# A change to a kernel

A Trainium2 kernel in raw Bass. Each change is traced through the code before it is run; then its result is given, and at the end why.

## The inputs

The reference program's inputs, by name, type and shape:

~~~text
x: float32 [4, 512, 512]
fside_BxS2xS2_0: float32 [4, 512, 512]
ctx_1024: float32 [4, 512, 256]
g_xattn: float32 [1]
g_ffn: float32 [1]
L0_ffn_gate_kernel: float32 [512, 8]
L0_ffn_wi_0: float32 [8, 512, 512]
L0_ffn_wi_1: float32 [8, 512, 512]
L0_ffn_wo: float32 [8, 512, 512]
~~~

## The kernel

This version passes the check below. Parts that the changes do not touch are left out, as marked.

~~~python
import concourse.bass as bass
from concourse import mybir
from concourse.alu_op_type import AluOpType as ALU
from contextlib import ExitStack
F32, BF16, F16 = mybir.dt.float32, mybir.dt.bfloat16, mybir.dt.float16
I32, U32 = mybir.dt.int32, mybir.dt.uint32
ACT = mybir.ActivationFunctionType
AX = mybir.AxisListType
P = 128
B, T, D = 4, 512, 512
I = 256
E, M, TOPK = 8, 512, 2
TJ = T // P
DC, IC, MC = D // P, I // P, M // P
NT = B * TJ
SLOT_TILES = B * T * TOPK // P + E - 1
IDX_COLS = SLOT_TILES + 3
ROW = D + E
EPS_Q, QMAX, EPS_LN = 1e-6, 127.0, 1e-5
MAGIC = 1.5 * 2.0 ** 23
KC = 3 * DC
KW = KC * M
RING = 4
SPLIT_SCALE = 2.0 ** 8
H_TOP = 2.0 ** 12
def program(nc, x, guw, dw, g_xattn, g_ffn, gate_kernel, wi_0, wi_1, wo, out):
    rows = nc.dram_tensor("token_rows", [B * T, ROW], F32, kind="Internal").ap()
    x_v = x.rearrange("b (j p) d -> b p j d", p=P)
    guw_v = guw.rearrange("b (r p) d -> b p r d", p=P)
    dw_v = dw.rearrange("b (r p) i -> b p r i", p=P)
    out_rows = out.rearrange("b t d -> (b t) d")
    out_v = out_rows.rearrange("(n p) d -> p n d", p=P)
    rows_v = rows.rearrange("(n p) c -> p n c", p=P)
    expert_v = [w.rearrange("e (c p) n -> e p c n", p=P) for w in (wi_0, wi_1, wo)]
    ctx = ExitStack()
    with ctx:
        def sb(name, shape, dt):
            return ctx.enter_context(nc.sbuf_tensor(name, shape, dt))
        def pb(name):
            return ctx.enter_context(nc.psum_tensor(name, [P, 512], F32))
        experts = sb("experts", [P, E, KC, 2, M], F16)
        flat = experts[:].rearrange("p e k h n -> p (e k h n)").bitcast(F32)
        LATE = 3
        cursor = [(E - LATE) * KW]
        def early(words):
            at = cursor[0]
            cursor[0] += words
            assert cursor[0] <= E * KW
            return flat[:, at:at + words]
        X1 = early(TJ * D).rearrange("p (j d) -> p j d", d=D)
        W1 = early(TJ * D).rearrange("p (r d) -> p r d", d=D)
        w1qT = early(DC * T // 2).bitcast(BF16).rearrange("p (c o) -> p c o", c=DC)
        xqT = early(DC * T // 2).bitcast(BF16).rearrange("p (c t) -> p c t", c=DC)
        T1 = early(8 * D).rearrange("p (k d) -> p k d", d=D)
        FREED = (cursor[0] - (E - LATE) * KW) // M
        XR = early(TJ * D).rearrange("p (j d) -> p j d", d=D)
        t2_words = early(8 * I)
        T2 = t2_words.rearrange("p (k i) -> p k i", i=I)
        XN2 = t2_words.rearrange("p (j d) -> p j d", d=D)
        A = early(TJ * I).rearrange("p (j i) -> p j i", i=I)
        W2 = early(TJ * I).rearrange("p (r i) -> p r i", i=I)
        xn2T = early(DC * T).rearrange("p (c t) -> p c t", c=DC)
        quantised = xn2T.rearrange("p c t -> p (c t)").bitcast(BF16)
        w2qT = quantised[:, 0:IC * T].rearrange("p (c o) -> p c o", c=IC)
        aqT = quantised[:, IC * T:2 * IC * T].rearrange("p (c t) -> p c t", c=IC)
        REGION = 3328
        region = sb("region", [P, REGION], F32)
        def part(at, words):
            assert at + words <= REGION
            return region[:, at:at + words]
# ... lines 71 to 74 left out
        OT = part(1792, 2 * D).rearrange("p (s d) -> p s d", s=2)
        logits_e = part(2816, T)
        onehot_b = part(0, 8 * P).bitcast(F16).rearrange("p (s n b) -> p s n b", s=2, b=P)
        onehot_u = part(0, E * P).bitcast(F16).rearrange("p (n b) -> p n b", b=P)
        onehot_a = part(8 * P, NT * IDX_COLS).bitcast(F16).rearrange("p (n a) -> p n a", a=IDX_COLS)
        RT = 8 * P + NT * IDX_COLS
        rt = [part(RT + P * k, P).rearrange("p (e n) -> p e n", e=E) for k in range(7)]
        slot_xy = part(RT + 2 * P, 6 * NT).rearrange("p (k n) -> p k n", k=3)
        slot_i = part(RT + 5 * P, 6 * NT).bitcast(I32).rearrange("p (k n) -> p k n", k=3)
        mask16 = part(RT + 7 * P, P // 2).bitcast(BF16).rearrange("p (n e) -> p n e", e=E)
        slot_work = part(RT + 3 * P, IDX_COLS * E).rearrange("p (n e) -> p n e", e=E)
        G = part(0, 2 * ROW).rearrange("p (s c) -> p s c", s=2)
        YS = part(2 * ROW, D)
        cwm = part(2 * ROW + D, E)
        cw_tile, hmax, hcap, hinv, cwy = (part(2 * ROW + D + E + k, 1) for k in range(5))
        ring = sb("ring", [P, RING, M], F32)
        XT = ring[:, 0, :].bitcast(F16).rearrange("p (h c s) -> p h c s", h=2, c=DC)
        HT = ring[:, 1, :].bitcast(F16).rearrange("p (h c s) -> p h c s", h=2, c=MC)
        SIL, HH = ring[:, 2, :], ring[:, 3, :]
        ident = sb("ident", [P, P], F32)
        upper = sb("upper", [P, P], BF16)
        ones = sb("ones", [P, P], BF16)
        gate_sb = sb("gate_sb", [P, DC, E], F32)
        bst = sb("bst", [P, 2, TJ, 6], F32)
        mv = sb("mv", [P, 2, TJ, 2], F32)
        var_eps = sb("var_eps", [P, 2, TJ], F32)
        sd = sb("sd", [P, 2, TJ], F32)
        rstd = sb("rstd", [P, 2, TJ], F32)
        shift = sb("shift", [P, 2, TJ], F32)
        amax = sb("amax", [P, 2, 2, 4], F32)
        amax_c = sb("amax_c", [P, 2, 2, 4], F32)
        amax_r = sb("amax_r", [P, 2, 4], F32)
        ratio = sb("ratio", [P, 2, 4], F32)
        smooth = sb("smooth", [P, 2, 2, 4], F32)
        rowmax = sb("rowmax", [P, 2, 2, 4], F32)
        qscale = sb("qscale", [P, 2, 2, 4], F32)
        qinv = sb("qinv", [P, 2, 2, 4], F32)
        gates = sb("gates", [P, 2], F32)
        tanh_g = sb("tanh_g", [P, 2], F32)
        logits = sb("logits", [P, TJ, E], F32)
        top = sb("top", [P, NT, 8], F32)
        choice = sb("choice", [P, NT, TOPK], F32)
        row_top = sb("row_top", [P, TJ, 8], F32)
        row_top_i = sb("row_top_i", [P, TJ, 8], U32)
        n_e = sb("n_e", [P, 4, E], F32)
        n_i = sb("n_i", [P, 2, E], I32)
        iota_e = sb("iota_e", [P, E], F32)
        spare_e = sb("spare_e", [P, E], F32)
        token16 = sb("token16", [P, 2], F16)
        iota_b = sb("iota_b", [P, P], F32)
        iota_p = sb("iota_p", [P, 1], F32)
        tidx = sb("tidx", [P, NT], F32)
        tm = sb("tm", [P, 5, IDX_COLS], F32)
        slot_expert = sb("slot_expert", [P, IDX_COLS], I32)
        slot_token = sb("slot_token", [P, IDX_COLS], I32)
        slot_onehot = sb("slot_onehot", [P, IDX_COLS, E], F32)
        idx_gather = sb("idx_gather", [P, 2], I32)
        idx_scatter = sb("idx_scatter", [P, 1], I32)
        TV = [pb(f"TV{k}") for k in range(2)]
        TA = [pb(f"TA{k}") for k in range(2)]
        RB = [pb(f"RB{k}") for k in range(2)]
        AC = [pb(f"AC{k}") for k in range(2)]
        counts = dict(
            x1_in=(1, 0), w1_in=(1, 0), w2_in=(0, 1), xr_in=(0, 1), x_out_done=(0, 1), rows_done=(0, 1),
            var1_ready=(1, 0), sd1_ready=(1, 0), norm1_ready=(1, 0), xn1_ready=(TJ, 0),
            var2_ready=(0, 1), sd2_ready=(0, 1), norm2_ready=(0, 1), xn2_ready=(0, TJ),
            tv_full=(2 * DC, 2 * IC), tv_free=(2 * DC, 2 * IC),
            ta_full=(2 * DC, 2 * IC + TJ), ta_free=(2 * DC, 2 * IC + TJ), ac_full=(TJ, TJ), ac_free=(TJ, TJ),
            ratio1_ready=(1, 0), root1_ready=(1, 0), smooth1_ready=(1, 0),
            ratio2_ready=(0, 1), root2_ready=(0, 1), smooth2_ready=(0, 1),
            s1_row_full=(1, 0), s1_row_ready=(1, 0), inv1_full=(1, 0), rows2_full=(0, 1), s2_row_ready=(0, 1),
            w1_scaled=(TJ, 0), w2_scaled=(0, TJ), qx_ready=(1, 0), qw1_ready=(1, 0), qa_ready=(0, 1), qw2_ready=(0, 1),
            magic1_ready=(8, 0), magic2_ready=(0, 8), scale1_full=(1, 0), scale1_ready=(1, 0),
            scale2_full=(0, 1), scale2_ready=(0, 1), silu_ready=(TJ, 0), a_ready=(TJ, 0),
            x2_ready=(0, TJ), logits_full=(0, 1), logits_sb=(0, 1), logits_t_full=(0, 1),
            high_ready=(KC, 0), low_ready=(KC, 0),
        )
        names = """ident_zero consts_ready gates_in gate_in experts_split tanh_ready w_out_done v_chain v_passed pe_passed
            exp_ready diff_ready cw_row_ready mask_ready counts_full onehot_ready
            onehot_u_ready spare_full onehot_used slots_ready p_chain p_passed
            weight_taken xT_full xT_high xT_low h0_full h1_full sil_ready hh_ready
            h_scaled hT_full hT_high hT_low y_full ys_ready ys_free cw_ready scattered""".split()
        S = {n: ctx.enter_context(nc.semaphore(n)) for n in list(counts) + names}
        gathered = [ctx.enter_context(nc.semaphore(f"gathered{s}")) for s in range(2)]
        chunk_in = [ctx.enter_context(nc.semaphore(f"chunk_in{k}")) for k in range(RING)]
        block = ctx.enter_context(nc.Block())
        DMA_UNIT = {n: 16 for n in ("x1_in", "w1_in", "w2_in", "xr_in", "x_out_done", "rows_done")}
        class Values:
            def __init__(self):
                self.step, self.past = None, 0
            def enter(self, step, past):
                self.step, self.past = step, past
            def at(self, name, n):
                first, second = counts[name]
                unit = DMA_UNIT.get(name, 1)
                if self.past == 0:
                    return unit * n
                if self.past == B:
                    return unit * (first + (B - 1) * (first + second) + n)
                return self.step * (unit * (first + second)) + unit * (first + n)
        def steps(engine, body, values):
            values.enter(None, 0)
            body(0, None)
            with engine.Fori(0, B - 1) as b:
                values.enter(b, 1)
                body(b + 1, b)
            values.enter(None, B)
            body(None, B - 1)
        def cols(ap, n):
            return ap.unsqueeze(2).to_broadcast([P, ap.shape[1], n])
        expert_chunk = [[expert_v[k // DC][:, :, k % DC, :]] for k in range(KC)]
        @block.sync
        def _(sp):
            def chunk(e, k):
                sp.dma_start(ring[:, k % RING, :],
                             expert_v[k // DC][bass.ds(e, 1), :, k % DC, :].rearrange("a p n -> (a p) n")
                             ).then_inc(chunk_in[k % RING], 16)
            for k in range(RING):
                chunk(0, k)
            for k in range(RING, KC):
                sp.wait_ge(S["low_ready"], k - RING + 1)
                chunk(0, k)
            with sp.Fori(1, E) as e:
                for k in range(KC):
                    sp.wait_ge(S["low_ready"], e * KC + k - RING + 1)
                    chunk(e, k)
        def high_part(act, e, k):
            act.wait_ge(chunk_in[k % RING], e * (16 * KC // RING) + 16 * (k // RING + 1))
            nc.scalar.activation(experts[:, bass.ds(e, 1), k, 0, :].rearrange("p a n -> p (a n)"), ring[:, k % RING, :],
                                 ACT.Copy, scale=SPLIT_SCALE)
            nc.scalar.activation(ring[:, k % RING, :], ring[:, k % RING, :], ACT.Copy,
                                 scale=SPLIT_SCALE).then_inc(S["high_ready"], 1)
        def low_part(pool, e, k):
            pool.wait_ge(S["high_ready"], e * KC + k + 1)
            at = experts[:, bass.ds(e, 1), k, :, :].rearrange("p a h n -> p (a h) n")
            nc.gpsimd.tensor_tensor(at[:, 1, :], ring[:, k % RING, :], at[:, 0, :],
                                    ALU.subtract).then_inc(S["low_ready"], 1)
        def split_turns(emit, engine, e, chunks, done=0):
            done, chunks = [done], done + chunks
            def some(n):
                for _ in range(min(n, chunks - done[0])):
                    emit(engine, e + done[0] // KC, done[0] % KC)
                    done[0] += 1
            return some
        def split_share(first, second):
            if second is None:
                return 0, 2 * KC
            return (B + 1, FREED) if first is None else (first + 1, KC)
        @block.vector
        def _(dve):
            V = nc.vector
            values = Values()
            chain = [0, 0]
            CHAIN = (12, 16)
            counts["v_chain"] = CHAIN
            def link(ins):
                chain[0] += 1
                ins.then_inc(S["v_chain"], 1)
                dve.wait_ge(S["v_chain"], values.at("v_chain", chain[0]))
            def gap():
                dve.sem_inc(S["v_passed"], 1)
            dve.sem_inc(S["tv_free"], 2)
            dve.sem_inc(S["ac_free"], 2)
            def body(first, second):
                chain[0] = 0
                at = values.at
                two = second is not None
                one = first is not None
                ac = [0]
                def statistics(h, tile_of, ready):
                    gap()
                    for j in range(TJ):
                        last = V.bn_stats(bst[:, h, j, :], tile_of(j))
                    link(last)
                    gap()
                    for j in range(TJ):
                        last = V.bn_aggr(mv[:, h, j, :], bst[:, h, j, :])
                    link(last)
                    V.tensor_scalar(var_eps[:, h, :], mv[:, h, :, 1], EPS_LN, None, ALU.add).then_inc(S[ready], 1)
                def normaliser(h, sd_ready, ready):
                    dve.wait_ge(S[sd_ready], at(sd_ready, 1))
                    link(V.reciprocal(rstd[:, h, :], sd[:, h, :]))
                    V.scalar_tensor_tensor(shift[:, h, :], mv[:, h, :, 0], -1.0, rstd[:, h, :],
                                           ALU.mult, ALU.mult).then_inc(S[ready], 1)
                def column_maxima(h, which, n):
                    for c in range(n):
                        dve.wait_ge(S["tv_full"], at("tv_full", tv[0] + 1))
                        V.tensor_reduce(amax[:, h, which, c:c + 1], TV[tv[0] % 2][:], axis=AX.X,
                                        op=ALU.max, apply_absolute_value=True).then_inc(S["tv_free"], 1)
                        tv[0] += 1
                def smoothing_ratio(h, n, ready):
                    dve.wait_ge(S["tv_free"], 2 + at("tv_free", tv[0]))
                    link(V.tensor_scalar(amax_c[:, h, :, 0:n], amax[:, h, :, 0:n], EPS_Q, None, ALU.max))
                    link(V.reciprocal(amax_r[:, h, 0:n], amax_c[:, h, 0, 0:n]))
                    V.tensor_tensor(ratio[:, h, 0:n], amax_c[:, h, 1, 0:n], amax_r[:, h, 0:n],
                                    ALU.mult).then_inc(S[ready], 1)
                def smoothing(h, n, root_ready, ready):
                    dve.wait_ge(S[root_ready], at(root_ready, 1))
                    link(V.tensor_scalar(smooth[:, h, 0, 0:n], smooth[:, h, 0, 0:n], EPS_Q, None, ALU.max))
                    V.reciprocal(smooth[:, h, 1, 0:n], smooth[:, h, 0, 0:n]).then_inc(S[ready], 1)
                def row_scales(h, which, tiles, ready):
                    link(V.tensor_reduce(rowmax[:, h, which, :], tiles, axis=AX.X, op=ALU.max,
                                         apply_absolute_value=True))
                    link(V.tensor_scalar(qscale[:, h, which, :], rowmax[:, h, which, :], EPS_Q, 1.0 / QMAX,
                                         ALU.max, ALU.mult))
                    V.reciprocal(qinv[:, h, which, :], qscale[:, h, which, :]).then_inc(S[ready], 1)
# ... lines 281 to 333 left out
                if two:
# ... lines 335 to 346 left out
                    link(V.tensor_copy(choice[:, bass.ds(second * TJ, TJ), :], row_top_i[:, :, 0:2]))
                want = (CHAIN[0] if one else 0) + (CHAIN[1] if two else 0)
                assert chain[0] <= want, chain[0]
                if chain[0] < want:
# ... lines 351 to 353 left out
            dve.wait_ge(S["ac_free"], 2 + TJ * 2 * B)
            base = sum(CHAIN) * B
            chain[0] = 0
            def link(ins):
                chain[0] += 1
                ins.then_inc(S["v_chain"], 1)
                dve.wait_ge(S["v_chain"], base + chain[0])
            oh = [rt[k].rearrange("p e n -> p (e n)").rearrange("p (n e) -> p n e", e=E) for k in range(2)]
            diff, prob1, prob2, den = (tm[:, k, 0:NT] for k in (1, 2, 3, 4))
            iota_ne = iota_e[:].unsqueeze(1).to_broadcast([P, NT, E])
            V.tensor_tensor(diff, top[:, :, 1], top[:, :, 0], ALU.subtract).then_inc(S["diff_ready"], 1)
            V.tensor_tensor(oh[0], iota_ne, choice[:, :, 0:1].to_broadcast([P, NT, E]), ALU.is_equal)
            link(V.tensor_tensor(oh[1], iota_ne, choice[:, :, 1:2].to_broadcast([P, NT, E]), ALU.is_equal))
            V.tensor_tensor(mask16, oh[0], oh[1], ALU.add).then_inc(S["mask_ready"], 1)
            dve.wait_ge(S["mask_ready"], 1)
            fl = lambda ap: ap.rearrange("p e n -> p (e n)")
            dve.wait_ge(S["counts_full"], 1)
            within, total = RB[0][:, 0:P].rearrange("p (e n) -> p e n", e=E), RB[1][:, 0:P]
            tot, run, before, rank = rt[3], rt[4], rt[5], rt[6]
            V.tensor_copy(fl(tot), total)
            link(V.memset(fl(rank), 1.0))
            link(V.tensor_tensor_scan(fl(run), fl(rank), fl(tot), 0.0, ALU.mult, ALU.add))
            link(V.tensor_tensor(fl(before), fl(run), fl(tot), ALU.subtract))
            V.tensor_tensor(n_e[:, 0, :], run[:, :, NT - 1], before[:, :, 0], ALU.subtract)
            link(V.tensor_tensor(rank, before, before[:, :, 0:1].to_broadcast([P, E, NT]), ALU.subtract))
            link(V.tensor_tensor(rank, within, rank, ALU.add))
            aside = slot_work[:, 0:2 * E, 0].rearrange("p (e n) -> p e n", n=2)
            link(V.tensor_tensor(aside, tidx[:, 0:2].unsqueeze(1).to_broadcast([P, E, 2]), rank[:, :, 0:2], ALU.subtract))
            link(V.scalar_tensor_tensor(aside, mask16[:, 0:2, :].rearrange("p n e -> p e n"), float(B * T), aside,
                                        ALU.mult, ALU.add))
            V.tensor_tensor(onehot_u, iota_b[:].unsqueeze(1).to_broadcast([P, 2 * E, P]),
                            cols(aside.rearrange("p e n -> p (e n)"), P), ALU.is_equal).then_inc(S["onehot_u_ready"], 1)
            tiles_e, tiles_run = n_e[:, 1, :], n_e[:, 2, :]
            link(V.tensor_scalar(n_e[:, 1, :], n_e[:, 0, :], float(P - 1), None, ALU.add))
            V.memset(n_e[:, 3, :], 1.0)
            link(V.tensor_copy(n_i[:, 0, :], n_e[:, 1, :]))
            link(V.tensor_scalar(n_i[:, 1, :], n_i[:, 0, :], 7, None, ALU.arith_shift_right))
            link(V.tensor_copy(tiles_e, n_i[:, 1, :]))
            link(V.tensor_tensor_scan(tiles_run, n_e[:, 3, :], tiles_e, 0.0, ALU.mult, ALU.add))
            link(V.tensor_tensor(n_e[:, 3, :], tiles_run, tiles_e, ALU.subtract))
            link(V.scalar_tensor_tensor(rank, cols(n_e[:, 3, :], NT), float(P), rank, ALU.mult, ALU.add))
            for k in range(2):
                last = V.tensor_tensor(rt[3 + k].rearrange("p e n -> p (e n)").rearrange("p (n e) -> p n e", e=E), oh[k],
                                rank.rearrange("p e n -> p n e"), ALU.mult)
            link(last)
            slot_kn = slot_xy[:, 0, :]
            for k in range(2):
                last = V.tensor_reduce(slot_xy[:, 0, k * NT:(k + 1) * NT],
                                       rt[3 + k].rearrange("p e n -> p (e n)").rearrange("p (n e) -> p n e", e=E),
                                       axis=AX.X, op=ALU.add)
            link(last)
            link(V.tensor_copy(slot_i[:, 0, :], slot_kn))
            V.tensor_scalar(slot_i[:, 1, :], slot_i[:, 0, :], 7, None, ALU.arith_shift_right)
            link(V.tensor_scalar(slot_i[:, 2, :], slot_i[:, 0, :], P - 1, None, ALU.bitwise_and))
            link(V.tensor_copy(slot_xy[:, 1:3, :], slot_i[:, 1:3, :]))
            link(V.tensor_tensor(onehot_a, iota_b[:, 0:IDX_COLS].unsqueeze(1).to_broadcast([P, 2 * NT, IDX_COLS]),
                                 cols(slot_xy[:, 1, :], IDX_COLS), ALU.is_equal))
            for k in range(2):
                V.tensor_tensor(onehot_a[:, k * NT:(k + 1) * NT], onehot_a[:, k * NT:(k + 1) * NT],
                                cols(tidx[:], IDX_COLS), ALU.mult)
            dve.wait_ge(S["spare_full"], 1)
            for t in range(4):
                at = slice(t * 8, t * 8 + 8)
                if t >= 2:
                    dve.wait_ge(S["onehot_used"], t - 1)
                V.tensor_tensor(onehot_b[:, t % 2], iota_b[:].unsqueeze(1).to_broadcast([P, 8, P]),
                                cols(slot_xy[:, 2, at], P), ALU.is_equal).then_inc(S["onehot_ready"], 1)
            dve.wait_ge(S["exp_ready"], 1)
            link(V.tensor_scalar(den, prob2, 1.0, None, ALU.add))
            link(V.reciprocal(prob1, den))
            link(V.tensor_tensor(prob2, prob2, prob1, ALU.mult))
            link(V.tensor_scalar(tm[:, 2:4, 0:NT], tm[:, 2:4, 0:NT], tanh_g[:, 1:2], None, ALU.mult))
            V.tensor_tensor(oh[0], oh[0], cols(prob1, E), ALU.mult)
            link(V.tensor_tensor(oh[1], oh[1], cols(prob2, E), ALU.mult))
            V.tensor_tensor(top[:], oh[0], oh[1], ALU.add).then_inc(S["cw_row_ready"], 1)
            iota_s = iota_b[:, 0:IDX_COLS]
            expert_of, first_of, count_of, pad_of, is_pad = (tm[:, k, :] for k in range(5))
            passed, product = slot_onehot[:], slot_work
            link(V.tensor_tensor(passed, cols(iota_s, E), tiles_run.unsqueeze(1).to_broadcast([P, IDX_COLS, E]), ALU.is_ge))
            V.tensor_reduce(expert_of, passed, axis=AX.X, op=ALU.add)
            link(V.tensor_tensor(product, passed, tiles_e.unsqueeze(1).to_broadcast([P, IDX_COLS, E]), ALU.mult))
            link(V.tensor_reduce(first_of, product, axis=AX.X, op=ALU.add))
            V.tensor_scalar(slot_expert[:], expert_of, float(E - 1), None, ALU.min)
            link(V.tensor_tensor(slot_onehot[:], iota_e[:].unsqueeze(1).to_broadcast([P, IDX_COLS, E]),
                                 cols(expert_of, E), ALU.is_equal))
            link(V.tensor_tensor(product, slot_onehot[:], n_e[:, 0, :].unsqueeze(1).to_broadcast([P, IDX_COLS, E]), ALU.mult))
            link(V.tensor_reduce(count_of, product, axis=AX.X, op=ALU.add))
            few, spare = n_e[:, 3, :], spare_e[:]
            V.tensor_scalar(few, n_e[:, 0, :], float(P), None, ALU.is_lt)
            link(V.tensor_scalar(spare, RB[1][:, P:P + E], iota_p[:, 0:1], None, ALU.subtract))
            link(V.tensor_tensor(spare, spare, few, ALU.mult))
            V.tensor_tensor(first_of, iota_s, first_of, ALU.subtract)
            link(V.tensor_tensor(product, slot_onehot[:], spare.unsqueeze(1).to_broadcast([P, IDX_COLS, E]), ALU.mult))
            V.tensor_reduce(pad_of, product, axis=AX.X, op=ALU.add)
            link(V.tensor_scalar(first_of, first_of, float(P), iota_p[:, 0:1], ALU.mult, ALU.add))
            link(V.tensor_tensor(is_pad, first_of, count_of, ALU.is_ge))
            link(V.tensor_scalar(pad_of, pad_of, iota_p[:, 0:1], None, ALU.add))
            V.tensor_tensor(first_of, first_of, count_of, ALU.is_lt)
            link(V.tensor_tensor(pad_of, pad_of, is_pad, ALU.mult))
            dve.wait_ge(S["onehot_used"], 4)
            V.tensor_tensor(slot_token[:], RB[0][:, 0:IDX_COLS], pad_of, ALU.add).then_inc(S["slots_ready"], 1)
            link(V.tensor_tensor(slot_onehot[:], slot_onehot[:], cols(first_of, E), ALU.mult))
            def take_weights(at, s, turn):
                dve.wait_ge(gathered[s], turn * 16)
                V.tensor_tensor(cwm, G[:, s, D:ROW], slot_onehot[:, bass.ds(at, 1), :].rearrange("p a e -> p (a e)"),
                                ALU.mult).then_inc(S["weight_taken"], 1)
            def x_low(at):
                dve.wait_ge(S["xT_high"], at + 1)
                V.scalar_tensor_tensor(XT[:, 1].rearrange("p c s -> p (c s)"), TV[0][:], SPLIT_SCALE,
                                       XT[:, 0].rearrange("p c s -> p (c s)"), ALU.mult,
                                       ALU.subtract).then_inc(S["xT_low"], 1)
            def h_low(at):
                dve.wait_ge(S["hT_high"], at + 1)
                V.scalar_tensor_tensor(HT[:, 1].rearrange("p c s -> p (c s)"), TV[1][:], 1.0,
                                       HT[:, 0].rearrange("p c s -> p (c s)"), ALU.mult,
                                       ALU.subtract).then_inc(S["hT_low"], 1)
            def hidden(at):
                dve.wait_ge(S["sil_ready"], at + 1)
                dve.wait_ge(S["h1_full"], at + 1)
                V.tensor_tensor(HH, SIL, AC[1][:], ALU.mult).then_inc(S["hh_ready"], 1)
                dve.wait_ge(S["hh_ready"], at + 1)
                V.tensor_reduce(hmax, HH, axis=AX.X, op=ALU.max,
                                apply_absolute_value=True).then_inc(S["v_chain"], 1)
                dve.wait_ge(S["v_chain"], v0 + at * 3 + 1)
                V.tensor_scalar(hcap, hmax, 1e-30, 1.0 / H_TOP, ALU.max, ALU.mult).then_inc(S["v_chain"], 1)
                dve.wait_ge(S["v_chain"], v0 + at * 3 + 2)
                V.reciprocal(hinv, hcap).then_inc(S["v_chain"], 1)
                dve.wait_ge(S["v_chain"], v0 + at * 3 + 3)
                V.tensor_scalar(HH, HH, hinv, None, ALU.mult).then_inc(S["h_scaled"], 1)
            def output(n):
                dve.wait_ge(S["y_full"], n)
                dve.wait_ge(S["ys_free"], n)
                V.tensor_scalar(YS, RB[0][:], cwy, None, ALU.mult).then_inc(S["ys_ready"], 1)
            def weights(at):
                V.tensor_reduce(cw_tile, cwm, axis=AX.X, op=ALU.add).then_inc(S["cw_ready"], 1)
                dve.wait_ge(S["cw_ready"], at * 2 + 1)
                V.scalar_tensor_tensor(cwy, cw_tile, SPLIT_SCALE ** -3, hcap, ALU.mult,
                                       ALU.mult).then_inc(S["cw_ready"], 1)
            v0 = base + chain[0]
            take_weights(0, 0, 1)
            x_low(0)
            hidden(0)
            dve.wait_ge(S["weight_taken"], 1)
            weights(0)
# ... lines 498 to 514 left out
        def _(act):
            C = nc.scalar
            values = Values()
            def load(dst, src, row, sem):
                act.dma_start(dst, src[bass.ds(row, 1)].rearrange("a p j d -> (a p) j d")).then_inc(S[sem], 16)
            load(X1, x_v, 0, "x1_in")
            load(W1, guw_v, 0, "w1_in")
            act.dma_start(gates[:, 0:1], g_xattn.unsqueeze(0).to_broadcast([P, 1])).then_inc(S["gates_in"], 16)
            act.dma_start(gates[:, 1:2], g_ffn.unsqueeze(0).to_broadcast([P, 1])).then_inc(S["gates_in"], 16)
            act.dma_start(gate_sb[:], gate_kernel.rearrange("(c p) e -> p c e", p=P)).then_inc(S["gate_in"], 16)
            load(W2, dw_v, 0, "w2_in")
# ... lines 526 to 530 left out
            def body(first, second):
                at = values.at
                one, two = first is not None, second is not None
                ta = [0]
                high = split_turns(high_part, act, *split_share(first, second))
                def evacuate(dst, bias):
                    act.wait_ge(S["ta_full"], at("ta_full", ta[0] + 1))
                    bank = TA[ta[0] % 2][:]
                    if len(dst.shape) == 3:
                        bank = bank.rearrange("p (c t) -> p c t", c=dst.shape[1])
                    C.activation(dst, bank, ACT.Copy, bias=bias).then_inc(S["ta_free"], 1)
                    ta[0] += 1
                def deviations(h, wait, ready):
                    act.wait_ge(S[wait], at(wait, 1))
                    C.activation(sd[:, h, :], var_eps[:, h, :], ACT.Sqrt).then_inc(S[ready], 1)
                def smooth_root(h, n, wait, ready):
                    act.wait_ge(S[wait], at(wait, 1))
                    C.activation(smooth[:, h, 0, 0:n], ratio[:, h, 0:n], ACT.Sqrt).then_inc(S[ready], 1)
                def normalise(h, wait, src, dst, ready):
                    act.wait_ge(S[wait], at(wait, 1))
                    for j in range(TJ):
                        C.activation(dst[:, j, :], src[:, j, :], ACT.Identity, bias=shift[:, h, j:j + 1],
                                     scale=rstd[:, h, j:j + 1]).then_inc(S[ready], 1)
                def round_rows(h, which, tiles, wait, ready):
                    act.wait_ge(S[wait], at(wait, 1))
                    for j in range(TJ):
                        C.activation(tiles[:, j, :], tiles[:, j, :], ACT.Copy, bias=MAGIC,
                                     scale=qinv[:, h, which, j:j + 1]).then_inc(S[ready], 1)
# ... lines 559 to 602 left out
                if one:
                    for j in range(TJ):
                        act.wait_ge(S["ac_free"], 2 + at("ac_free", (TJ if two else 0) + j + 1))
                        C.activation(T1[:, 4 + j, 0:I], T1[:, j, 0:I], ACT.Silu).then_inc(S["silu_ready"], 1)
                if two:
# ... lines 608 to 613 left out
                if not one:
                    act.wait_ge(S["x1_in"], 16 * (B + 1))
                    act.wait_ge(S["w1_in"], 16 * (B + 1))
                high(3 * KC)
                if two:
                    act.wait_ge(S["x_out_done"], at("x_out_done", 1))
# ... lines 620 to 622 left out
            act.wait_ge(S["diff_ready"], 1)
            C.activation(tm[:, 3, 0:NT], tm[:, 1, 0:NT], ACT.Exp).then_inc(S["exp_ready"], 1)
            act.wait_ge(S["ac_free"], 2 + 2 * TJ * B)
            act.wait_ge(S["w2_in"], 16 * (B + 1))
            act.wait_ge(S["xr_in"], 16 * (B + 1))
            high = split_turns(high_part, act, B + 1, 3 * KC - FREED, FREED)
            high(10)
            act.wait_ge(S["cw_row_ready"], 1)
            act.dma_start(rows_v[:, :, D:ROW], top[:]).then_inc(S["w_out_done"], 16)
            high(3 * KC)
            def x_high(at):
                act.wait_ge(S["xT_full"], at + 1)
                C.activation(XT[:, 0].rearrange("p c s -> p (c s)"), TV[0][:], ACT.Copy,
                             scale=SPLIT_SCALE).then_inc(S["xT_high"], 1)
            def silu(at):
                act.wait_ge(S["h0_full"], at + 1)
                C.activation(SIL, AC[0][:], ACT.Silu, scale=SPLIT_SCALE ** -2).then_inc(S["sil_ready"], 1)
            def h_high(at):
                act.wait_ge(S["hT_full"], at + 1)
                C.activation(HT[:, 0].rearrange("p c s -> p (c s)"), TV[1][:], ACT.Copy).then_inc(S["hT_high"], 1)
            act.wait_ge(S["low_ready"], KC * E)
            x_high(0)
            silu(0)
# ... lines 646 to 654 left out
        def _(pe):
            T_ = nc.tensor
# ... lines 657 to 659 left out
            def body(first, second):
                at = values.at
                one, two = first is not None, second is not None
                tv, ta, ac = [0], [0], [0]
                def transposes(k, banks, full, free, tiles):
                    pe.wait_ge(S[free], 1 + at(free, k[0]))
                    for n, t in enumerate(tiles):
                        last = T_.transpose(banks[k[0] % 2][:, n * P:(n + 1) * P], t, ident[:])
                    last.then_inc(S[full], 1)
                    k[0] += 1
                def to_vector(tiles):
                    transposes(tv, TV, "tv_full", "tv_free", tiles)
                def to_scalar(tiles):
                    transposes(ta, TA, "ta_full", "ta_free", tiles)
                def chunks(tiles, n):
                    return [[tiles[:, j, c * P:(c + 1) * P] for j in range(TJ)] for c in range(n)]
                def spread(bank, at_col, col, n):
                    for c in range(n):
                        last = T_.matmul(bank[:, at_col + c * P:at_col + (c + 1) * P],
                                         col[:, c:c + 1].to_broadcast([P, P]), ident[:], start=True, stop=True)
                    return last
                def product(aT, wT, n):
                    for j in range(TJ):
                        pe.wait_ge(S["ac_free"], 1 + at("ac_free", ac[0]))
                        for c in range(n):
                            last = T_.matmul(AC[j % 2][:], aT[:, c, j * P:(j + 1) * P], wT[:, c, :],
                                             start=(c == 0), stop=(c == n - 1))
                        last.then_inc(S["ac_full"], 1)
                        ac[0] += 1
# ... lines 689 to 760 left out
            for t in range(4):
                pe.wait_ge(S["onehot_ready"], t + 1)
                for n in range(t * 8, t * 8 + 8):
                    last = T_.matmul(RB[0][:, 0:IDX_COLS], onehot_b[:, t % 2, n % 8, :], onehot_a[:, n, :],
                                     start=(n == 0), stop=(n == 2 * NT - 1))
                last.then_inc(S["onehot_used"], 1)
            def transpose_x(s, turn):
                pe.wait_ge(gathered[s], turn * 16)
                for c in range(DC):
                    last = T_.transpose(TV[0][:, c * P:(c + 1) * P], G[:, s, c * P:(c + 1) * P], ident[:])
                last.then_inc(S["xT_full"], 1)
            def transpose_h():
                for c in range(MC):
                    last = T_.transpose(TV[1][:, c * P:(c + 1) * P], HH[:, c * P:(c + 1) * P], ident[:])
                last.then_inc(S["hT_full"], 1)
            def split_product(bank, act_T, expert, k0, full):
                for c in range(DC):
                    w = experts[:, bass.ds(expert, 1), k0 + c, :, :].rearrange("p a h n -> p (a h) n")
                    for n, (ah, wh) in enumerate(((0, 0), (0, 1), (1, 0))):
                        last = T_.matmul(bank[:], act_T[:, ah, c, :], w[:, wh, :],
                                         start=(c == 0 and n == 0), stop=(c == DC - 1 and n == 2))
                last.then_inc(S[full], 1)
            pe.wait_ge(S["slots_ready"], 1)
            first = pe.value_load(slot_expert[0:1, 0:1], min_val=0, max_val=E - 1)
            transpose_x(0, 1)
            pe.wait_ge(S["low_ready"], KC * E)
            pe.wait_ge(S["xT_low"], 1)
            split_product(AC[0], XT, first, 0, "h0_full")
            split_product(AC[1], XT, first, DC, "h1_full")
            transpose_x(1, 1)
            with pe.Fori(1, SLOT_TILES // 2 + 1) as pair:
                for s in range(2):
                    i = pair * 2 + (s - 1)
                    expert = pe.value_load(slot_expert[0:1, bass.ds(i, 1)], min_val=0, max_val=E - 1)
                    before = pe.value_load(slot_expert[0:1, bass.ds(i - 1, 1)], min_val=0, max_val=E - 1)
                    pe.wait_ge(S["xT_low"], i + 1)
                    pe.wait_ge(S["sil_ready"], i)
                    split_product(AC[0], XT, expert, 0, "h0_full")
                    pe.wait_ge(S["h_scaled"], i)
                    transpose_h()
                    split_product(AC[1], XT, expert, DC, "h1_full")
                    transpose_x(s, pair + 1)
                    pe.wait_ge(S["hT_low"], i)
                    pe.wait_ge(S["cw_ready"], i * 2)
                    split_product(RB[0], HT, before, 2 * DC, "y_full")
            last_expert = pe.value_load(slot_expert[0:1, SLOT_TILES - 1:SLOT_TILES], min_val=0, max_val=E - 1)
            pe.wait_ge(S["h_scaled"], SLOT_TILES)
            transpose_h()
            pe.wait_ge(S["hT_low"], SLOT_TILES)
            split_product(RB[0], HT, last_expert, 2 * DC, "y_full")
        @block.gpsimd
        def _(pool):
            G_ = nc.gpsimd
            values = Values()
            imprecise = dict(allow_small_or_imprecise_dtypes=True)
            G_.memset(ident[:], 0.0).then_inc(S["ident_zero"], 1)
            G_.memset(upper[:], 1.0).then_inc(S["ident_zero"], 1)
            G_.memset(ones[:], 1.0)
            G_.iota(iota_e[:], pattern=[[1, E]], base=0, channel_multiplier=0, **imprecise)
            G_.iota(iota_b[:], pattern=[[1, P]], base=0, channel_multiplier=0, **imprecise)
            G_.iota(iota_p[:], pattern=[[0, 1]], base=0, channel_multiplier=1, **imprecise)
            G_.iota(tidx[:], pattern=[[P, NT]], base=0, channel_multiplier=1, **imprecise)
            G_.iota(token16[:], pattern=[[P, 2]], base=0, channel_multiplier=1, **imprecise)
            pool.wait_ge(S["ident_zero"], 2)
            G_.affine_select(out=upper[:], in_=upper[:], compare_op=ALU.is_gt, fill=0.0, base=0,
                             pattern=[[1, P]], channel_multiplier=-1)
            G_.affine_select(out=ident[:], in_=ident[:], compare_op=ALU.not_equal, fill=1.0, base=0,
                             pattern=[[-1, P]], channel_multiplier=1).then_inc(S["consts_ready"], 1)
            def body(first, second):
                at = values.at
                one, two = first is not None, second is not None
                low = split_turns(low_part, pool, *split_share(first, second))
                low(2)
                if two:
                    pool.wait_ge(S["s2_row_ready"], at("s2_row_ready", 1))
                    for j in range(TJ):
                        G_.tensor_tensor(T2[:, j, :], W2[:, j, :], s2_row, ALU.mult).then_inc(S["w2_scaled"], 1)
                low(3)
                if one:
                    pool.wait_ge(S["s1_row_ready"], at("s1_row_ready", 1))
                    for j in range(TJ):
                        G_.tensor_tensor(T1[:, j, :], W1[:, j, :], s1_row, ALU.mult).then_inc(S["w1_scaled"], 1)
                low(2)
                if two:
                    pool.wait_ge(S["xr_in"], at("xr_in", 1))
                    for j in range(TJ):
                        pool.wait_ge(S["ac_free"], 2 + at("ac_free", j + 1))
                        G_.tensor_tensor(XR[:, j, :], XR[:, j, :], OT[:, j % 2, :], ALU.add).then_inc(S["x2_ready"], 1)
                low(2)
                if one:
                    for j in range(TJ):
                        pool.wait_ge(S["silu_ready"], at("silu_ready", j + 1))
                        G_.tensor_tensor(A[:, j, :], T1[:, 4 + j, 0:I], T1[:, j, I:2 * I],
                                         ALU.mult).then_inc(S["a_ready"], 1)
                low(3 * KC)
            steps(pool, body, values)
            def take(dst, at, n):
                G_.tensor_copy(dst, slot_token[:, bass.ds(at, 1)]).then_inc(S["p_chain"], 1)
                pool.wait_ge(S["p_chain"], n)
                pool.sem_inc(S["p_passed"], 1)
            def gather(s):
                G_.indirect_dma_start(out=G[:, s, :], out_offset=None, in_=rows,
                                      in_offset=bass.IndirectOffsetOnAxis(ap=idx_gather[:, s:s + 1], axis=0),
                                      ).then_inc(gathered[s], 16)
            def scatter():
                G_.indirect_dma_start(out=out_rows, in_=YS, in_offset=None, compute_op=ALU.add,
                                      out_offset=bass.IndirectOffsetOnAxis(ap=idx_scatter[:, 0:1], axis=0),
                                      ).then_inc(S["scattered"], 16)
            low = split_turns(low_part, pool, B + 1, 3 * KC - FREED, FREED)
            low(3 * KC)
            pool.wait_ge(S["slots_ready"], 1)
            pool.wait_ge(S["w_out_done"], 16)
            pool.wait_ge(S["rows_done"], 16 * B)
            pool.wait_ge(S["x_out_done"], 16 * B)
            for at in range(2):
                take(idx_gather[:, at:at + 1], at, at + 1)
                gather(at)
            for at in range(2, 4):
                pool.wait_ge(S["xT_full"], at - 1)
                pool.wait_ge(S["weight_taken"], at - 1)
                take(idx_gather[:, at - 2:at - 1], at, at + 1)
                gather(at - 2)
            pool.sem_inc(S["ys_free"], 1)
            with pool.Fori(1, SLOT_TILES // 2 + 1) as pair:
                for s in range(2):
                    k = pair * 2 + s
                    take(idx_scatter[:], k - 2, k * 2 + 1)
                    pool.wait_ge(S["ys_ready"], k - 1)
                    pool.sem_inc(S["p_passed"], 1)
                    scatter()
                    pool.wait_ge(S["xT_full"], k + 1)
                    pool.wait_ge(S["weight_taken"], k + 1)
                    take(idx_gather[:, s:s + 1], k + 2, k * 2 + 2)
                    gather(s)
                    pool.wait_ge(S["scattered"], (k - 1) * 16)
                    pool.sem_inc(S["ys_free"], 1)
            take(idx_scatter[:], SLOT_TILES - 1, SLOT_TILES * 2 + 3)
            pool.wait_ge(S["ys_ready"], SLOT_TILES)
            scatter()
            pool.wait_ge(S["scattered"], SLOT_TILES * 16)
            pool.wait_ge(gathered[0], (IDX_COLS + 1) // 2 * 16)
            pool.wait_ge(gathered[1], IDX_COLS // 2 * 16)
_INS = ["x", "fside_BxS2xS2_0", "ctx_1024", "g_xattn", "g_ffn", "L0_ffn_gate_kernel", "L0_ffn_wi_0", "L0_ffn_wi_1", "L0_ffn_wo"]
def kernel(**inputs):
    import numpy as np
    import concourse.bacc as bacc
    from concourse.bass_utils import run_bass_kernel_spmd
    nc = bacc.Bacc("TRN2", target_bir_lowering=False, num_devices=1, dynamic_dma_scratch_size=4096)
    arrays, args = {}, []
    for name in _INS:
        a = np.ascontiguousarray(inputs[name])
        arrays[f"in_{name}"] = a
        args.append(nc.dram_tensor(f"in_{name}", a.shape, mybir.dt.from_np(a.dtype), kind="ExternalInput").ap())
    args.append(nc.dram_tensor("out", (B, T, D), F32, kind="ExternalOutput").ap())
# ... lines 915 to 917 left out
~~~

## The check

Each version is built for the chip and then run in the instruction-level simulator with its race detector on. The run must end, and the outputs must be finite and agree with the reference within bounds. A version can fail by a data race, a semaphore race, a deadlock, NaN or inf, wrong values, a read of memory that it has not written, or a refusal by the build. The simulator fills memory that was never written with NaN and refuses most reads of bytes that still belong to an earlier tile. The race detector takes semaphore waits and drains, with what follows from them, as order. Queue order serves between TensorE's matmuls and transposes, except in the row-tile case below; on another engine it does not order a compute instruction's write after an earlier compute instruction's read, whatever the distance. It also counts as data races, when nothing orders them, two engines on one PSUM bank and 32-partition quadrant, reads included; two matmuls from different row tiles of one tiling mode into one bank and quadrant; and two Pool instructions in which different Q7 cores both read or both write the same 16 partitions, the cores being counted from each operand's start partition. A wait on an engine's compute instruction covers its earlier compute instructions. Most reads of SBUF or PSUM bytes last written under another tensor's name are refused, padding included.

## Change 1, to the kernel above

~~~diff
--- before.py
+++ after.py
@@ -20,6 +20,7 @@
 MAGIC = 1.5 * 2.0 ** 23
 KC = 3 * DC
 KW = KC * M
+LAST_LOWS = 6
 RING = 4
 SPLIT_SCALE = 2.0 ** 8
 H_TOP = 2.0 ** 12
@@ -122,6 +123,7 @@
         spare_e = sb("spare_e", [P, E], F32)
         token16 = sb("token16", [P, 2], F16)
         iota_b = sb("iota_b", [P, P], F32)
+        iota16 = sb("iota16", [P, P], F16)
         iota_p = sb("iota_p", [P, 1], F32)
         tidx = sb("tidx", [P, NT], F32)
         tm = sb("tm", [P, 5, IDX_COLS], F32)
@@ -204,11 +206,12 @@
                                  ACT.Copy, scale=SPLIT_SCALE)
             nc.scalar.activation(ring[:, k % RING, :], ring[:, k % RING, :], ACT.Copy,
                                  scale=SPLIT_SCALE).then_inc(S["high_ready"], 1)
-        def low_part(pool, e, k):
-            pool.wait_ge(S["high_ready"], e * KC + k + 1)
+        def low_part(engine, e, k):
+            engine.wait_ge(S["high_ready"], e * KC + k + 1)
             at = experts[:, bass.ds(e, 1), k, :, :].rearrange("p a h n -> p (a h) n")
-            nc.gpsimd.tensor_tensor(at[:, 1, :], ring[:, k % RING, :], at[:, 0, :],
-                                    ALU.subtract).then_inc(S["low_ready"], 1)
+            compute = nc.vector if engine is nc.vector else nc.gpsimd
+            compute.tensor_tensor(at[:, 1, :], ring[:, k % RING, :], at[:, 0, :],
+                                  ALU.subtract).then_inc(S["low_ready"], 1)
         def split_turns(emit, engine, e, chunks, done=0):
             done, chunks = [done], done + chunks
             def some(n):
@@ -406,18 +409,16 @@
             V.tensor_scalar(slot_i[:, 1, :], slot_i[:, 0, :], 7, None, ALU.arith_shift_right)
             link(V.tensor_scalar(slot_i[:, 2, :], slot_i[:, 0, :], P - 1, None, ALU.bitwise_and))
             link(V.tensor_copy(slot_xy[:, 1:3, :], slot_i[:, 1:3, :]))
-            link(V.tensor_tensor(onehot_a, iota_b[:, 0:IDX_COLS].unsqueeze(1).to_broadcast([P, 2 * NT, IDX_COLS]),
-                                 cols(slot_xy[:, 1, :], IDX_COLS), ALU.is_equal))
-            for k in range(2):
-                V.tensor_tensor(onehot_a[:, k * NT:(k + 1) * NT], onehot_a[:, k * NT:(k + 1) * NT],
-                                cols(tidx[:], IDX_COLS), ALU.mult)
             dve.wait_ge(S["spare_full"], 1)
             for t in range(4):
-                at = slice(t * 8, t * 8 + 8)
                 if t >= 2:
                     dve.wait_ge(S["onehot_used"], t - 1)
-                V.tensor_tensor(onehot_b[:, t % 2], iota_b[:].unsqueeze(1).to_broadcast([P, 8, P]),
-                                cols(slot_xy[:, 2, at], P), ALU.is_equal).then_inc(S["onehot_ready"], 1)
+                for m in range(t * 8, t * 8 + 8):
+                    V.tensor_scalar(onehot_a[:, m, :], iota16[:, 0:IDX_COLS], slot_xy[:, 1, m:m + 1],
+                                    tidx[:, m % NT:m % NT + 1], ALU.is_equal, ALU.mult)
+                    last = V.tensor_scalar(onehot_b[:, t % 2, m % 8, :], iota16[:], slot_xy[:, 2, m:m + 1], None,
+                                           ALU.is_equal)
+                last.then_inc(S["onehot_ready"], 1)
             dve.wait_ge(S["exp_ready"], 1)
             link(V.tensor_scalar(den, prob2, 1.0, None, ALU.add))
             link(V.reciprocal(prob1, den))
@@ -453,6 +454,9 @@
             dve.wait_ge(S["onehot_used"], 4)
             V.tensor_tensor(slot_token[:], RB[0][:, 0:IDX_COLS], pad_of, ALU.add).then_inc(S["slots_ready"], 1)
             link(V.tensor_tensor(slot_onehot[:], slot_onehot[:], cols(first_of, E), ALU.mult))
+            dve.wait_ge(S["low_ready"], E * KC - LAST_LOWS)
+            for k in range(KC - LAST_LOWS, KC):
+                low_part(nc.vector, E - 1, k)
             def take_weights(at, s, turn):
                 dve.wait_ge(gathered[s], turn * 16)
                 V.tensor_tensor(cwm, G[:, s, D:ROW], slot_onehot[:, bass.ds(at, 1), :].rearrange("p a e -> p (a e)"),
@@ -820,6 +824,7 @@
             G_.iota(iota_b[:], pattern=[[1, P]], base=0, channel_multiplier=0, **imprecise)
             G_.iota(iota_p[:], pattern=[[0, 1]], base=0, channel_multiplier=1, **imprecise)
             G_.iota(tidx[:], pattern=[[P, NT]], base=0, channel_multiplier=1, **imprecise)
+            G_.iota(iota16[:], pattern=[[1, P]], base=0, channel_multiplier=0, **imprecise)
             G_.iota(token16[:], pattern=[[P, 2]], base=0, channel_multiplier=1, **imprecise)
             pool.wait_ge(S["ident_zero"], 2)
             G_.affine_select(out=upper[:], in_=upper[:], compare_op=ALU.is_gt, fill=0.0, base=0,
~~~

### Trace

1. Hunks in order.
 - `LAST_LOWS = 6` is a new constant.
 - `iota16` is a new SBUF tensor [128, 128] F16.
 - `low_part` takes an engine and picks Vector or Pool. It touches `ring`, `experts`, `high_ready`, `low_ready`.
 - The whole-block build of `onehot_a` and its link go. 32 pairs of `tensor_scalar` now write `onehot_a[:, m, :]` and `onehot_b`, and `onehot_ready` rises on each group's last.
 - Vector gets `dve.wait_ge(S["low_ready"], E * KC - LAST_LOWS)` and six `low_part` calls for expert 7.
 - Pool gets an iota that fills `iota16`.

2. Does `iota16` fit? `experts` takes 8·12·2·512·2 = 196608 bytes per partition, `region` 13312, `ring` 8192: 218112. The printed small tensors add 6396 (among them `slot_onehot` 1344, `tm` 840, `ident`, `iota_b` and `top` 512 each), and `iota16` adds 256. The sum is 224764. The limit is a little under 229376 minus the 4096 of `dynamic_dma_scratch_size`, or about 225100. About 350 bytes remain. Rounding each small tensor up to 32 bytes would cost about 228 more, so it still fits.

3. Is `iota16` written before Vector reads it? Pool writes it before the `affine_select` that increments `consts_ready`, and a wait on that instruction covers the earlier iota. Vector's own wait on `consts_ready` would be in lines left out. Independently, Vector's printed `dve.wait_ge(S["counts_full"], 1)` follows PE work, whose own waits are also partly left out. Nothing printed points to a fault here. Values 0 to 127 are exact in F16.

4. Are the new one-hot operands sound? `IDX_COLS` is 32 + 7 + 3 = 42 and `NT` is 16. For m = 0 the scalars are `slot_xy[:, 1, 0:1]` and `tidx[:, 0:1]`; for m = 17, columns 17 and 1; for m = 31, columns 31 and 15. `slot_xy` has 2·NT = 32 columns, so all are in range. Both pointer scalars are F32, and the Trainium skill (DVE scalar operands) asks only that the two share a dtype. The product is at most 15·128 + 127 = 2047, exact in F16. The old form gave the same is_equal then multiply.

5. Does the removed link leave a read unordered? `link(V.tensor_copy(slot_xy[:, 1:3, :], ...))` remains and precedes both reads. The removed link protected only the in-place multiply, which no longer exists. `onehot_a` occupies words 1024 to 1695 and `onehot_b` 0 to 1023, and `rt` starts at 1696, so there is no overlap among them. PE for group t reads rows 8t to 8t+7, all issued before the `onehot_ready` increment of that group, and a wait on the last covers the earlier ones. Reuse of `onehot_b` slot 0 at t = 2 waits for `onehot_used` 1, and slot 1 at t = 3 waits for 2. `v0 = base + chain[0]` recomputes the chain offset with one link fewer. This part is consistent.

6. Which low parts does Pool still issue? FREED is (2048 + 2048 + 1024 + 1024 + 4096) / 512 = 20. `split_share` gives Pool 24 chunks in the first body, 12 in each of the three middle trips (experts 2, 3, 4), and 20 from expert 5 in the last body: 80. After the steps stands the unchanged `low = split_turns(low_part, pool, B + 1, 3 * KC - FREED, FREED)` and `low(3 * KC)`. Inside, `done` starts at 20 and `chunks` becomes 36, so Pool issues 16 more, the last being expert 7, k = 11. Pool reaches 96 = E·KC alone. No hunk takes six from it.

7. What do the six Vector calls touch? After `low_ready` ≥ 96 − 6 = 90, Vector runs `low_part(nc.vector, 7, k)` for k = 6 to 11. The first waits for `high_ready` ≥ 7·12 + 6 + 1 = 91, reads `ring[:, 2, :]` and writes `experts[:, 7, 6, 1, :]`. Pool's 91st low part reads the same ring slot and writes exactly the same 512 F16 elements. Is there an edge between the two? Vector's wait of 90 covers only Pool's first 90. `high_ready` comes from ACT and says nothing of Pool's 91st. Pool's `low_part` waits only on `high_ready`. Vector did increment `slots_ready` earlier, but Pool waits on that only after all its lows. The two writes to the same bytes are unordered, on every schedule: a data race.

8. Is the ring slot safe for Vector? SP reloads slot 2 with chunk k = 10 after `wait_ge(S["low_ready"], 7·12 + 10 − 4 + 1)` = 91. Pool's 91st increment satisfies that, while Vector may not yet have read chunk 6. If Vector is late, slot 2 already holds chunk 10, and Vector stores the residue of chunk 10 minus the high part of chunk 6, which is wrong. ACT's in-place rescale of slot 2 for k = 10 is unordered against Vector's read as well.

9. What becomes of `low_ready`? It now ends at 96 + 6 = 102. SP's waits of 91 and 92 and the waits of `KC * E` = 96 on ACT and PE can be met by a mix of Pool's and Vector's increments, which is a semaphore race. PE could even pass 96 with some of Pool's writes pending. No wait goes unmet, since the extra increments only raise the count, so there is no hang.

10. Other engine conditions of the new subtraction: both SBUF inputs and the output span partitions 0 to 127 and start in one quadrant, with F32 and F16 inputs as on Pool. The operands look legal.

11. Weighing. The one-hot rewrite and `iota16` hold up in what is printed. The Vector share of the lows duplicates Pool's last six instead of replacing them. The duplicate write and the stale ring read come with Vector's first added instruction, before its first extra increment, so an unordered access should be met ahead of the mixed semaphore and of any wrong value. The semaphore race is the nearest alternative label. The forecast is a data race on `experts[:, 7, 6..11, 1, :]` and `ring`.

Verdict before the run: it fails with a data race (chance of passing: 3 in 100).

### Result

The version failed with a data race.

~~~text
RaceCondition: Single-core race (core 0)
READ(ring) without proper synchronization with prior op WRITE(ring) that updates chunk_in2 to 384, but this READ only waited on chunk_in2 >= 368. The prior op is SDMA packets on HWDGE queue of SP (qSPDynamicHW) engines 0,1,2,3,4,5,6,7,8,9,10,11,12,13,14,15 (#94 on engine 0).
Prior Instruction I-136 :  SP DMACopy wait:S[low_ready]>=R[SP_tmp_133] out=[dt.float32@ring_set+1024:[[2048, 128], [1, 512]], R64[SP_bcreg0_lo:SP_bcreg0_hi]] in=[dt.float32@in_L0_ffn_wo_set:R[SP_tmp_100][[512, 128], [1, 512]], R64[SP_bcreg0_lo:SP_bcreg0_hi]] queue=qSPDynamicHW mode=Copy oob_is_err=True cce_op=AluOpType.bypass single_packet=False ant_dge_precooked=True  update:S[chunk_in2]+=16
Current Instruction I-763 : DVE TensorTensor wait:S[high_ready]>=91 out=[dt.float16@experts_set+92672:[[98304, 128], [1, 512]]] in=[dt.float32@ring_set+1024:[[2048, 128], [1, 512]], dt.float16@experts_set+92160:[[98304, 128], [1, 512]]] op=AluOpType.subtract  update:S[low_ready]++1
~~~

## Trying a fix

Steps 6 and 8 found it. I-763 is Vector's k = 6 read of `ring` at offset 1024, slot 2. `chunk_in2` 368 is expert 7's chunk 6; 384 is chunk 10, loaded by I-136 once Pool's undiminished share raised `low_ready` to 91. Pool must stop at 90.

~~~diff
--- before.py
+++ after.py
@@ -872,5 +872,5 @@
                                       out_offset=bass.IndirectOffsetOnAxis(ap=idx_scatter[:, 0:1], axis=0),
                                       ).then_inc(S["scattered"], 16)
-            low = split_turns(low_part, pool, B + 1, 3 * KC - FREED, FREED)
+            low = split_turns(low_part, pool, B + 1, 3 * KC - FREED - LAST_LOWS, FREED)
             low(3 * KC)
             pool.wait_ge(S["slots_ready"], 1)
~~~

Pool now issues 36 - 20 - 6 = 10 closing lows, ending at expert 7, k = 5. Only Vector raises `low_ready` from 91 to 96, after its wait for 90, so reloads of slots 2 and 3 follow its reads and no increments mix. The new risk is a deadlock, but `cw_row_ready` and `slots_ready` both precede Vector's lows, and Pool's 90 wait on nothing Vector issues later. A fault in a left-out line remains possible. Chance of passing: 90 in 100.

The patched version passed the check.

The pass confirms the cut of Pool's closing share to 10 and shows that no deadlock or second fault was hidden, for this check; the patched version was not run on a chip. The patch cures the fault and adds no wait. It gives up nothing of the change: Vector keeps its six low parts and the one-hot rewrite stays. No run tested that rewrite or `iota16` alone.

## Why change 1 failed

The rule comes from the code: SP takes `low_ready` as leave to reload a ring slot, so the increment that meets its wait must be ordered after the slot's last reader. Before the change that reader was Pool, and its own subtraction made the increment.

A chip would be harmed too: a late Vector would subtract chunk 6's high part from chunk 10's data and store that in `experts`.

The trace in hindsight. The forecast was right. Steps 6 and 8 decided it, and both hold. Step 7's duplicate write to `experts` and step 9's mixed increments up to 102 follow from the same uncut share, but the message shows neither. The patched version has neither: Pool makes increments 1 to 90, and Vector, after its wait for 90, makes 91 to 96. Step 3 leaned partly on left-out waits. The message does not show that `iota16` was ready in time, though the patched version keeps those lines and its pass settles it for the check. The pass also bears out, for the check, that the tensors of step 2 fit and that the one-hot rewrite of steps 4 and 5 works.

To carry over. When a share of a counted job moves to another engine, count what the old engine still issues. Then check that each increment which frees a shared buffer slot comes from the slot's actual last reader, or is ordered after it.
